# A change to a kernel

A Trainium2 kernel in raw Bass for eight cores. Each change is traced through the code before it is run; then its result is given, and at the end why.

## The inputs

From the reference program:

~~~python
kernel_name = 'mk_prb_d1_jaxref_2048_abe282'
def setup_inputs(seed: int = 0):
    np.random.seed(seed)
    _w = jnp.asarray
    def _L0_attn_setup():
        import jax, jax.numpy as jnp
        import numpy as np
        E, H, KVH, D = (2048, 16, 4, 128)
        HG, R, SYM, VAN = (12, 32, 4, 4)
        BASE = 10000
        EPS = 1e-06
        def _rms_norm(x, w):
            return x * jax.lax.rsqrt(jnp.mean(x * x, axis=-1, keepdims=True) + EPS) * w
        def _rotate_half(x):
            x1, x2 = jnp.split(x, 2, axis=-1)
            return jnp.concatenate([-x2, x1], axis=-1)
        def _rope(q, k):
            S = q.shape[2]
            inv_freq = 1.0 / BASE ** (jnp.arange(0, D, 2, dtype=jnp.float32) / D)
            t = jnp.arange(S, dtype=jnp.float32)
            freqs = jnp.outer(t, inv_freq)
            emb = jnp.concatenate([freqs, freqs], axis=-1)
            cos = jnp.cos(emb)[None, None].astype(q.dtype)
            sin = jnp.sin(emb)[None, None].astype(q.dtype)
            return (q * cos + _rotate_half(q) * sin, k * cos + _rotate_half(k) * sin)
        key = jax.random.key(seed)
        ks = jax.random.split(key, 9)
        B, S = (1, 2048)
        std = 0.02
        return {'x': jax.random.normal(ks[0], (B, S, E), jnp.float32), 'Wq': jax.random.normal(ks[1], (E, E), jnp.float32) * std, 'Wk': jax.random.normal(ks[2], (KVH * D, E), jnp.float32) * std, 'Wv': jax.random.normal(ks[3], (KVH * D, E), jnp.float32) * std, 'Wo': jax.random.normal(ks[4], (E, E), jnp.float32) * std, 'q_norm_w': jnp.ones((D,), jnp.float32), 'k_norm_w': jnp.ones((D,), jnp.float32), 'Wrq': jax.random.normal(ks[5], (HG * R, E), jnp.float32) * 0.01, 'Wrk': jax.random.normal(ks[6], (HG * R, E), jnp.float32) * 0.01, 'graph_scale': jax.random.normal(ks[7], (HG,), jnp.float32) * 0.1}
    _L0_attn_in = _L0_attn_setup()
    def _L0_ffn_setup():
        import jax, jax.numpy as jnp
        import numpy as np
        key = jax.random.key(seed)
        k1, k2, k3, k4, k5 = jax.random.split(key, 5)
        B, L, H, N = (2, 2048, 2048, 8192)
        x = jax.random.normal(k1, (B, L, H), dtype=jnp.float32)
        W0 = jax.random.normal(k2, (N, H), dtype=jnp.float32) * (1.0 / np.sqrt(H))
        bias0 = jax.random.normal(k3, (N,), dtype=jnp.float32) * 0.02
        W1 = jax.random.normal(k4, (H, N), dtype=jnp.float32) * (1.0 / np.sqrt(N))
        bias1 = jax.random.normal(k5, (H,), dtype=jnp.float32) * 0.02
        return {'x': x, 'W0': W0, 'bias0': bias0, 'W1': W1, 'bias1': bias1}
    _L0_ffn_in = _L0_ffn_setup()
    _d = {
        "L0_attn_x": _L0_attn_in["x"],
        "L0_attn_Wq": _L0_attn_in["Wq"],
        "L0_attn_Wk": _L0_attn_in["Wk"],
        "L0_attn_Wv": _L0_attn_in["Wv"],
        "L0_attn_Wo": _L0_attn_in["Wo"],
        "L0_attn_q_norm_w": _L0_attn_in["q_norm_w"],
        "L0_attn_k_norm_w": _L0_attn_in["k_norm_w"],
        "L0_attn_Wrq": _L0_attn_in["Wrq"],
        "L0_attn_Wrk": _L0_attn_in["Wrk"],
        "L0_attn_graph_scale": _L0_attn_in["graph_scale"],
        "L0_ffn_W0": _L0_ffn_in["W0"],
        "L0_ffn_bias0": _L0_ffn_in["bias0"],
        "L0_ffn_W1": _L0_ffn_in["W1"],
        "L0_ffn_bias1": _L0_ffn_in["bias1"],
    }
    _x0 = _d["L0_attn_x"]
    _d["L0_attn_x"] = jax.random.normal(jax.random.fold_in(jax.random.key(seed), 1), (8, 2048, 2048), dtype=_x0.dtype)
    del _x0
    return _d
~~~

## The kernel

This version passes the check below. Parts that the changes do not touch are left out, as marked.

~~~python
import contextlib
import numpy as np
import ml_dtypes
import concourse.bass as bass
import concourse.mybir as mybir
from concourse.bass_utils import run_bass_kernel_spmd
F32 = mybir.dt.float32
BF16 = mybir.dt.bfloat16
AF = mybir.ActivationFunctionType
ALU = mybir.AluOpType
AX = mybir.AxisListType
BFD = ml_dtypes.bfloat16
E = 2048
H = 16
KVH = 4
D = 128
HG = 12
SYM = 4
NEC = 16
WBS = 4
CBS = 8
LAG = 3
O_LAG = 17
INV_SQRT_D = float(1.0 / np.sqrt(np.float32(128.0)))
C_NEGC, C_EPSLN, C_EPSRMS, C_INV_E, C_INV_D, C_HALF, C_ZERO, C_ONE, C_NEGH, C_NEG1 = range(10)
class Use:
    def __init__(self, slot, load, released_by):
        self.slot = slot
        self.load = load
        self.released_by = released_by
def weight_plan(NN):
    load, held, done = [0] * (WBS + 3), [None] * (WBS + 3), {}
    plan = {}
    def use(key, slot):
        load[slot] += 1
        before = held[slot]
        done[key[0]] = done.get(key[0], 0) + 1
        held[slot] = (key[0], done[key[0]])
        plan[key] = Use(slot, 16 * load[slot], before)
# ... lines 40 to 55 left out
def build(S):
    NT = S // 128
    NSC = S // 512
    nc = bass.Bass("TRN2", target_bir_lowering=False)
    d_x = nc.dram_tensor("x", [S, E], F32, kind="ExternalInput").ap()
    d_xT = nc.dram_tensor("xT", [E, S], F32, kind="ExternalInput").ap()
    d_wq = nc.dram_tensor("wq", [H, 128, NEC, 128], F32, kind="ExternalInput").ap()
    d_wk = nc.dram_tensor("wk", [KVH, 128, NEC, 128], F32, kind="ExternalInput").ap()
    d_wv = nc.dram_tensor("wv", [128, 4, 4, 512], F32, kind="ExternalInput").ap()
    d_wrq = nc.dram_tensor("wrq", [3, 128, NEC, 128], F32, kind="ExternalInput").ap()
    d_wrk = nc.dram_tensor("wrk", [3, 128, NEC, 128], F32, kind="ExternalInput").ap()
    d_wo = nc.dram_tensor("wo", [16, 128, NEC, 128], F32, kind="ExternalInput").ap()
    d_w0 = nc.dram_tensor("w0", [64, 128, NEC, 128], F32, kind="ExternalInput").ap()
    d_w1 = nc.dram_tensor("w1", [16, 128, 64, 128], F32, kind="ExternalInput").ap()
    d_qnw = nc.dram_tensor("qnw", [128, 1], F32, kind="ExternalInput").ap()
    d_knw = nc.dram_tensor("knw", [128, 1], F32, kind="ExternalInput").ap()
    d_cos = nc.dram_tensor("costab", [128, S], F32, kind="ExternalInput").ap()
    d_sin = nc.dram_tensor("sintab", [128, S], F32, kind="ExternalInput").ap()
    d_rotm = nc.dram_tensor("rotm", [128, 128], BF16, kind="ExternalInput").ap()
    d_ident = nc.dram_tensor("ident", [128, 128], BF16, kind="ExternalInput").ap()
    d_mask = nc.dram_tensor("maskbuf", [128, 128], BF16, kind="ExternalInput").ap()
    d_gs = nc.dram_tensor("gs2", [128, 3], F32, kind="ExternalInput").ap()
    d_hm = nc.dram_tensor("headmask", [128, 4], F32, kind="ExternalInput").ap()
    d_b0 = nc.dram_tensor("b0r", [128, 64], F32, kind="ExternalInput").ap()
    d_b1 = nc.dram_tensor("b1r", [128, 16], F32, kind="ExternalInput").ap()
    d_cst = nc.dram_tensor("cst", [128, 10], F32, kind="ExternalInput").ap()
    d_onesm = nc.dram_tensor("onesm", [128, 128], BF16, kind="ExternalInput").ap()
    d_y1sp = nc.dram_tensor("y1sp", [E, S], BF16, kind="Internal").ap()
    d_xsp = nc.dram_tensor("xsp", [2, 128, NEC * 512], BF16, kind="Internal").ap()
    d_out = nc.dram_tensor("outT", [E, S], F32, kind="ExternalOutput").ap()
    NN = NSC * H
    KT_O = 0
    V_O = KT_O + 4 * S
    RSQ_O = V_O + NT * 512
    RSK_O = RSQ_O + 3 * S
    QT_O = RSK_O + 3 * S
    AT_O = QT_O + 4 * 512
    P_O = AT_O + 2 * 16 * 512
    WB_O = P_O + 4 * 2048
    TK_O = WB_O + WBS * 2048
    ARENA = 64 * 1024
    XS_O = V_O
    KQSQ_O = P_O
    KRAW_O = P_O + 3 * 512
    KT1_O = P_O + 6 * 512
    KT2_O = P_O + 9 * 512
    KLN_O = P_O + 10 * 512
    KRS_O = P_O + 12 * 512
    plan = weight_plan(NN)
    cx = contextlib.ExitStack()
    EC = cx.enter_context
    xnT = EC(nc.sbuf_tensor("xnT", [128, NEC * S], BF16))
    ar = EC(nc.sbuf_tensor("ar", [128, ARENA], BF16))
    xst = ar[:, XS_O:XS_O + 2 * 4096].bitcast(F32)
    tmp = EC(nc.sbuf_tensor("tmp", [128, 6 * 1024], BF16))
# ... lines 111 to 119 left out
    qln = tmp[:, 2048:3072].bitcast(F32)
    qrs = tmp[:, 3072:4096].bitcast(F32)
    y1s = [tmp[:, 4096 + i * 512:4096 + (i + 1) * 512] for i in range(4)]
    krs = ar[:, KRS_O:KRS_O + 2048].bitcast(F32)
    klnb = ar[:, KLN_O:KLN_O + 1024].bitcast(F32)
    cstS = EC(nc.sbuf_tensor("cstS", [128, 10], F32))
    qnwS = EC(nc.sbuf_tensor("qnwS", [128, 2], F32))
    knwS = EC(nc.sbuf_tensor("knwS", [128, 1], F32))
    hmS = EC(nc.sbuf_tensor("hmS", [128, 4], F32))
    gsS = EC(nc.sbuf_tensor("gsS", [128, 4], F32))
    b0S = EC(nc.sbuf_tensor("b0S", [128, 64], F32))
    b1S = EC(nc.sbuf_tensor("b1S", [128, 16], F32))
    lnS = EC(nc.sbuf_tensor("lnS", [128, 16], F32))
    rotmS = EC(nc.sbuf_tensor("rotmS", [128, 128], BF16))
    identS = EC(nc.sbuf_tensor("identS", [128, 128], BF16))
    onesmS = EC(nc.sbuf_tensor("onesmS", [128, 128], BF16))
    maskS = EC(nc.sbuf_tensor("maskS", [128, 128], BF16))
    statS = EC(nc.sbuf_tensor("statS", [128, 128], F32))
    scb = [EC(nc.psum_tensor("sc%d" % i, [128, 1024], F32)) for i in range(2)]
    ps = [scb[i // 2][:, i % 2 * 512:(i % 2 + 1) * 512] for i in range(4)]
    ps += [EC(nc.psum_tensor("ps%d" % i, [128, 512], F32))[:, :] for i in range(4, 8)]
    trb = [ps[i].bitcast(BF16) for i in (6, 7)]
    def sem(name):
        return EC(nc.semaphore(name))
# ... lines 144 to 161 left out
    s_xev = [sem("xn_first_half_evicted"), sem("xn_second_half_evicted")]
    s_gs = sem("gshalf_done")
    s_qw = sem("q_weight_scaled")
    s_kr = sem("kr_group_matmuls_done")
# ... lines 166 to 172 left out
    s_kt2 = sem("k_sin_product_done")
    s_rev = sem("r_evicted")
    s_vmm = sem("v_matmuls_done")
    s_vev = sem("v_evicted")
    s_qmm = sem("q_matmuls_done")
    s_qsq = sem("q_squares_done")
    s_dmm = sem("q_sumsq_matmul_done")
    s_qln = sem("q_log_done")
    s_qrs = sem("q_rms_factor_done")
    s_qraw = sem("q_scaled")
    s_qt1 = sem("q_cos_product_done")
    s_rot = sem("q_rot_matmul_done")
    s_qt2 = sem("q_sin_product_done")
    s_qT = sem("q_rope_done")
    s_kT = sem("k_rope_done")
    s_z = sem("head_rows_ready")
    s_sc = sem("score_piece_done")
    s_mall = sem("row_max_ready")
    s_max = sem("negated_max_ready")
    s_d = sem("max_step_ready")
    s_exp = sem("exp_done")
    s_w = sem("piece_weights_done")
    s_scl = sem("row_scaled")
    s_ptr = sem("p_batches_transposed")
    s_pev = sem("p_batches_evicted")
    s_av = sem("av_matmuls_done")
# ... lines 199 to 211 left out
    LN_SLOT = {0: 0, 2: 1, 4: 2, 6: 3}
    def xn(ec, t):
        return (t // 512) * NEC * 512 + ec * 512 + t % 512
    def slot_at(slot):
        return WB_O + slot * 2048 if slot < WBS else AT_O + (12288, 8192, 10240)[slot - WBS]
    def tab_at(i):
        return TK_O + i % 2 * 1024
    def pieces(u):
        out = []
        for r in range(2):
            L = 128 * (u // 32 * 4 + u % 2 * 2 + r + 1)
            if L <= 1024:
                out.append((r, 0, L))
            else:
                m = 512 if L <= 1280 else 1024
                out += [(r, 0, m), (r, m, L)]
        return out
    first_piece = [0]
    for u in range(2 * NN):
        first_piece.append(first_piece[-1] + len(pieces(u)))
    def row_len(u, r):
        return 128 * (u // 32 * 4 + u % 2 * 2 + r + 1)
    def p_at(u, r):
        if u < 32:
            return P_O + u % 4 * 1024 + r * 512
        if u < 64:
            return P_O + u % 4 * 2048 + r * 1024
        return u % 4 // 2 * 4096 + r * 2048 + (8192 if u % 2 else P_O)
    def p_in(u):
        return xnT if u >= 64 and u % 2 else ar
    def p_freed(u):
        if u >= 68 or 4 <= u < 32 or 36 <= u < 64:
            return u - 4
        return {32: 29, 33: 31, 64: 61, 66: 63}.get(u)
    def pt_of(v):
        w = row_len(v, 1) * 2 - 128
        if v < 32:
            o = P_O + 4096 + v % 4 * 1024
            return ar[:, o:o + w]
        o = v % 4 * 2048 if v < 64 else v % 2 * 4096
        return xnT[:, o:o + w]
    def pt_freed(v):
        if v >= 64:
            return {64: 62, 65: 64}.get(v, v - 1)
        return v - 3 if v % 32 >= 4 else 0
    def batches(v):
        return (row_len(v, 1) // 128 + 3) // 4
# ... lines 259 to 261 left out
    def by_vector(v, b):
        return v >= 64 and b == 1
    def batch_out(v, b):
        pt = pt_of(v)
        x, y = b * 1024, min(b * 1024 + 1024, row_len(v, 1) * 2 - 128)
        return pt[:, x:y], trb[1][:, 0:y - x]
    def stat(u, i, n=1, step=1):
        o = u % 4 * 32 + i
        return statS[:, o:o + n * step:step]
    def v_bank(tt):
        return ps[tt % 4] if tt < 4 else ps[6]
    def z_at(i):
        return (AT_O + 14336 if i < 16 else WB_O + 6144) + i % 4 * 512
    def z_head(i):
        return i // 16 * H + (i % 16 // 2 if i % 16 < 2 * SYM else i % 16 - SYM)
    def z_first(n):
        return n // H * 16 + (n % H * 2 if n % H < SYM else n % H + SYM)
    def o_bank(o):
        return ps[6] if o < 48 else ps[5 + o % 2]
    def wb(u, i):
        return ar[:, slot_at(u.slot) + i * 128:slot_at(u.slot) + (i + 1) * 128]
    def cring(n):
        return xnT[:, (n + 4) % CBS * 2048:((n + 4) % CBS + 1) * 2048]
    def released(u):
        stage, n = u.released_by
        if stage == "k":
            return s_kr, 30 + n
        if stage == "r":
            return s_kr, 35 + n
        if stage == "v":
            return s_vmm, 16
        return {"q": s_qmm, "o": s_omm}[stage], n
    def xn_half(t, half):
        o = t // 4 * NEC * 512 + half * 8 * 512
        return xnT[:, o:o + 8 * 512].rearrange("p (e t) -> p e t", t=512)[:, :, t % 4 * 128:t % 4 * 128 + 128]
    def ln_at(t):
        return t % 2 * 8
    def ffn_done(n):
        p, r = n // 128, n % 128
        if r < 64:
            return s_w0mm, 2 * (64 * p + r + 1)
        return s_w1blk, 64 * p + r - 63
    def sync_program(e):
        for t in range(NT):
            if t >= 2:
                e.wait_ge(s_norm, t - 1)
            e.dma_start(xst[:, t % 2 * 2048:(t % 2 + 1) * 2048],
                        d_x[t * 128:(t + 1) * 128, :]).then_inc(s_feed[t % 2], 16)
        for half in range(2):
            e.wait_ge(s_xev[half], NT)
        for c in range(2):
            e.dma_start(d_xsp[c, :, :], xnT[:, c * NEC * 512:(c + 1) * NEC * 512]).then_inc(s_xsp, 16)
        def out_tile(n):
            p, eoc, c = n // 32, n % 32 // 2, n % 2
            c += 2 * (1 - p)
            return slice(eoc * 128, (eoc + 1) * 128), slice(c * 512, (c + 1) * 512)
        def store(n):
            r, k = out_tile(n)
            e.wait_ge(s_f2, n + 1)
            e.dma_start(d_out[r, k], fst[:, 512 + n % 2 * 512:1024 + n % 2 * 512]).then_inc(s_out[n % 2], 16)
        e.wait_ge(s_y1ev, 64)
        for i in range(4):
# ... lines 324 to 340 left out
    def vector_program(e):
        step = 0
        def normalise(t):
# ... lines 344 to 346 left out
            if t >= 2:
                e.wait_ge(s_norm, t - 1)
            e.reduce_sum(lnS[:, a:a + 1], xs, axis=AX.X).then_inc(s_sum, 1)
            e.wait_ge(s_sum, t + 1)
            e.wait_ge(s_sq, t + 1)
            e.tensor_scalar(lnS[:, a + 2:a + 4], lnS[:, a:a + 2], 1.0 / 2048.0, None,
                            ALU.mult).then_inc(s_mom, 1)
            e.wait_ge(s_mom, t + 1)
            e.scalar_tensor_tensor(lnS[:, a + 4:a + 5], lnS[:, a + 2:a + 3], lnS[:, a + 2:a + 3],
                                   lnS[:, a + 3:a + 4], ALU.mult, ALU.subtract).then_inc(s_var, 1)
            e.wait_ge(s_rs, t + 1)
            if t >= 2:
                e.wait_ge(s_xtr, 2 * t - 2)
            e.tensor_scalar(xnr[t % 2], xs, lnS[:, a + 2:a + 3], lnS[:, a + 6:a + 7],
                            ALU.subtract, ALU.mult).then_inc(s_norm, 1)
        def evict_xn(t):
            e.wait_ge(s_xtr, 2 * t + 2)
            e.tensor_copy(xn_half(t, 1), trb[1].rearrange("p (e t) -> p e t", t=128)).then_inc(s_xev[1], 1)
        for t in range(4):
            normalise(t)
            if t:
                evict_xn(t - 1)
        evict_xn(3)
        e.wait_ge(s_const, 160)
        e.tensor_scalar(gsS[:, 3:4], gsS[:, 0:1], 0.5, None, ALU.mult).then_inc(s_gs, 1)
        e.tensor_scalar(qnwS[:, 1:2], qnwS[:, 0:1], INV_SQRT_D, None, ALU.mult).then_inc(s_qw, 1)
        for c in range(NSC):
            for s in range(10):
                if c < NSC - 1 and s in LN_SLOT:
                    normalise(4 * (c + 1) + LN_SLOT[s])
                if c < NSC - 1 and s - 3 in LN_SLOT:
                    evict_xn(4 * (c + 1) + LN_SLOT[s - 3])
                if 2 <= s <= 5:
                    k = s - 2
# ... lines 381 to 384 left out
                    if n >= 3:
                        e.wait_ge(s_krot, n - 2)
                        e.wait_ge(s_kt1, n - 2)
                    e.scalar_tensor_tensor(ar[:, raw:raw + 512], ps[(10 * c + k) % 4][:, :], knwS[:, 0:1],
                                           krs[:, n % 2 * 512:(n % 2 + 1) * 512],
                                           ALU.mult, ALU.mult).then_inc(s_kraw, 1)
                    e.wait_ge(s_kraw, n + 1)
                    if k == 0:
# ... lines 393 to 395 left out
                    e.tensor_tensor(ar[:, t1:t1 + 512], ar[:, raw:raw + 512],
                                    ar[:, tab_at(c):tab_at(c) + 512], ALU.mult).then_inc(s_kt1, 1)
                if 4 <= s <= 7:
                    k = s - 4
# ... lines 400 to 404 left out
                    e.tensor_tensor(ar[:, KT2_O:KT2_O + 512], ps[5],
                                    ar[:, tab_at(c) + 512:tab_at(c) + 1024],
                                    ALU.mult).then_inc(s_kt2, 1)
                    e.wait_ge(s_kt2, n + 1)
                    e.wait_ge(s_kt1, n + 1)
# ... lines 410 to 412 left out
        def scale_q(n):
            i = 4 + n // 16
            e.wait_ge(s_qrs, n + 1)
            if n:
                e.wait_ge(s_rot, n)
                e.wait_ge(s_qt1, n)
            e.scalar_tensor_tensor(qraw, ps[6], qnwS[:, 1:2], qrs, ALU.mult, ALU.mult).then_inc(s_qraw, 1)
            e.wait_ge(s_qraw, n + 1)
            if n % 16 == 0:
                e.wait_ge(s_tab[i % 2], 32 * (i // 2 + 1))
            if n:
                e.wait_ge(s_qT, n)
            e.tensor_tensor(qt1, qraw, ar[:, tab_at(i):tab_at(i) + 512], ALU.mult).then_inc(s_qt1, 1)
        def rotate_q(n):
            i = 4 + n // 16
            qo = QT_O + n % 4 * 512
            e.wait_ge(s_rot, n + 1)
            if n:
                e.wait_ge(s_qT, n)
            e.tensor_tensor(qt2, ps[5], ar[:, tab_at(i) + 512:tab_at(i) + 1024], ALU.mult).then_inc(s_qt2, 1)
            e.wait_ge(s_qt2, n + 1)
            e.wait_ge(s_qt1, n + 1)
            e.tensor_tensor(ar[:, qo:qo + 512], qt1, qt2, ALU.add).then_inc(s_qT, 1)
        def tiny(ins):
            nonlocal step
            ins.then_inc(s_dve, 1)
            step += 1
            e.wait_ge(s_dve, step)
# ... lines 441 to 453 left out
        def scale_row(u, r):
            L, p, t = row_len(u, r), p_at(u, r), p_in(u)
            m = pieces(u)[2 * r][2] if u >= 64 else L
            if m < L:
                e.tensor_scalar(t[:, p + m:p + L], t[:, p + m:p + L], stat(u, 27 + 2 * r), None, ALU.mult)
            e.tensor_scalar(t[:, p:p + m], t[:, p:p + m], stat(u, 26 + 2 * r), None, ALU.mult).then_inc(s_scl, 1)
        def evict_p(v, b):
            e.wait_ge(s_ptr, first_batch[v] + b + 1)
            if b == 1 and pt_freed(v):
                e.wait_ge(s_av, pt_freed(v))
            to, bank = batch_out(v, b)
            e.tensor_copy(to, bank).then_inc(s_pev, 1)
        e.wait_ge(s_qw, 1)
        scale_q(0)
# ... lines 468 to 470 left out
        for u in range(2 * NN):
# ... lines 472 to 475 left out
            for k, (r, a, b) in enumerate(cut):
                e.wait_ge(s_sc, pc + 1)
                e.tensor_reduce(stat(u, 2 * r + (a > 0)), scb[pc % 2][:, 0:b - a], axis=AX.X, op=ALU.max,
                                negate=True).then_inc(s_max, 1)
# ... lines 480 to 510 left out
        for n in range(64):
# ... lines 512 to 518 left out
            e.wait_ge(s_y1l[par], 16 * (n // 2 + 1))
            e.scalar_tensor_tensor(fst[:, 0:512], ps[4 + n % 4][:, :], b1S[:, eoc:eoc + 1],
                                   y1l[:, par * 512:(par + 1) * 512], ALU.add, ALU.add).then_inc(s_f1, 1)
            e.wait_ge(s_f1, n + 1)
# ... lines 523 to 528 left out
    def scalar_program(e):
# ... lines 530 to 536 left out
            e.activation(sqd, xst[:, f % 2 * 2048:(f % 2 + 1) * 2048], AF.Square,
                         accum_out=lnS[:, a + 1:a + 2]).then_inc(s_sq, 1)
            e.wait_ge(s_var, t + 1)
            e.activation(lnS[:, a + 5:a + 6], lnS[:, a + 4:a + 5], AF.Ln, bias=cstS[:, C_EPSLN:C_EPSLN + 1],
                         scale=cstS[:, C_NEG1:C_NEG1 + 1]).then_inc(s_lnl, 1)
            e.wait_ge(s_lnl, t + 1)
            e.activation(lnS[:, a + 6:a + 7], lnS[:, a + 5:a + 6], AF.Exp,
                         scale=cstS[:, C_NEGH:C_NEGH + 1]).then_inc(s_rs, 1)
        e.dma_start(cstS[:, :], d_cst[:, :]).then_inc(s_cst, 16)
        for dst, csrc in ((qnwS[:, 0:1], d_qnw), (knwS, d_knw), (gsS[:, 0:3], d_gs), (hmS, d_hm), (b0S, d_b0), (b1S, d_b1),
                          (rotmS, d_rotm), (identS, d_ident), (onesmS, d_onesm), (maskS, d_mask)):
            e.dma_start(dst[:, :], csrc[:, :]).then_inc(s_const, 16)
        e.wait_ge(s_cst, 16)
        def evict_xn(t):
            e.wait_ge(s_xtr, 2 * t + 1)
            e.activation(xn_half(t, 0), trb[0].rearrange("p (e t) -> p e t", t=128), AF.Copy).then_inc(s_xev[0], 1)
        for t in range(4):
            normalise(t)
            if t:
                evict_xn(t - 1)
        evict_xn(3)
        e.wait_ge(s_gs, 1)
        for c in range(NSC):
            for s in range(10):
# ... lines 561 to 577 left out
                                 scale=cstS[:, C_INV_D:C_INV_D + 1]).then_inc(s_kln, 1)
                    e.wait_ge(s_kln, n + 1)
                    if n >= 2:
                        e.wait_ge(s_kraw, n - 1)
                    e.activation(krs[:, n % 2 * 512:(n % 2 + 1) * 512], klnb, AF.Exp,
                                 scale=cstS[:, C_NEGH:C_NEGH + 1]).then_inc(s_krs, 1)
                if s >= 4:
                    i = s - 4
                    e.wait_ge(s_kr, 10 * c + s + 1)
                    if i < 3:
                        ro = RSQ_O + i * S + c * 512
                        e.activation(ar[:, ro:ro + 512], ps[(10 * c + s) % 4][:, :], AF.Copy).then_inc(s_rev, 1)
                    else:
                        ro = RSK_O + (i - 3) * S + c * 512
                        gcol = 3 if i == 3 else i - 3
                        e.activation(ar[:, ro:ro + 512], ps[(10 * c + s) % 4][:, :], AF.Identity,
                                     scale=gsS[:, gcol:gcol + 1]).then_inc(s_rev, 1)
        def evict_v(tt):
            e.wait_ge(s_vmm, tt + 1)
            if tt == 0:
                e.wait_ge(s_norm, NT)
            e.activation(ar[:, V_O + tt * 512:V_O + (tt + 1) * 512], v_bank(tt),
                         AF.Copy).then_inc(s_vev, 1)
        def square_q(n):
            e.wait_ge(s_qmm, n + 1)
            if n:
                e.wait_ge(s_dmm, n)
            else:
                e.wait_ge(s_xtr, 2 * NT)
            e.activation(qsq, ps[6], AF.Square).then_inc(s_qsq, 1)
        def rms_q(n):
            e.wait_ge(s_dmm, n + 1)
            if n:
                e.wait_ge(s_qrs, n)
            e.activation(qln, ps[5], AF.Ln, bias=cstS[:, C_EPSRMS:C_EPSRMS + 1],
                         scale=cstS[:, C_INV_D:C_INV_D + 1]).then_inc(s_qln, 1)
            e.wait_ge(s_qln, n + 1)
            if n:
                e.wait_ge(s_qraw, n)
            e.activation(qrs, qln, AF.Exp, scale=cstS[:, C_NEGH:C_NEGH + 1]).then_inc(s_qrs, 1)
        def evict_av(v):
            sc, h, pr = v // 32, v // 2 % 16, v % 2
            e.wait_ge(s_av, v + 1)
            if sc >= 2 and v % 32 == 0:
                e.wait_ge(s_omm, 16 * (sc - 1))
            ao = AT_O + sc % 2 * 8192 + h * 512 + pr * 256
            e.activation(ar[:, ao:ao + 256], ps[4][:, 0:256], AF.Copy).then_inc(s_aT, 1)
        def evict_y1(o):
            e.wait_ge(s_omm, o + 1)
            if o >= 4:
                e.wait_ge(s_y1st[o % 4], 16 * (o // 4))
            e.activation(y1s[o % 4], o_bank(o), AF.Copy).then_inc(s_y1ev, 1)
        def wait_for_p(u):
            if p_freed(u) is not None:
                e.wait_ge(s_ptr, first_batch[p_freed(u) + 1])
            elif u in (34, 35):
                e.wait_ge(s_av, 30 + 2 * (u - 34))
            elif u == 65:
                e.wait_ge(s_xsp, 32)
                e.wait_ge(s_qmm, 32)
        def evict_p(v, b):
            e.wait_ge(s_ptr, first_batch[v] + b + 1)
            if b == 0 and pt_freed(v):
                e.wait_ge(s_av, pt_freed(v))
            if v == 32 and b == 0:
                e.wait_ge(s_xsp, 32)
                e.wait_ge(s_qmm, 16)
            to, bank = batch_out(v, b)
            e.activation(to, bank, AF.Copy).then_inc(s_pev, 1)
        def gelu(p, j, half):
            if p and j % 16 == 0 and half == 0:
                e.wait_ge(s_w1blk, 64 - 3 + j // 16)
            g = (64 * p + j) * 2 + half
            e.wait_ge(s_w0mm, g + 1)
            e.activation(ar[:, j * 1024 + half * 512:j * 1024 + (half + 1) * 512], ps[g % 4],
                         AF.Gelu, bias=b0S[:, j:j + 1]).then_inc(s_gelu, 1)
        square_q(0)
        evict_v(0)
# ... lines 656 to 706 left out
    def tensor_program(e):
        e.wait_ge(s_const, 160)
        def bank_free(G):
            if G < 4:
                return
            c, s = (G - 4) // 10, (G - 4) % 10
            if G - 4 >= 40:
                e.wait_ge(s_vev, G - 43)
            elif s < 4:
                e.wait_ge(s_kraw, 4 * c + s + 1)
            else:
                e.wait_ge(s_rev, 6 * c + s - 3)
        def transpose_xn(t):
            e.wait_ge(s_norm, t + 1)
            for half in range(2):
                if t:
                    e.wait_ge(s_xev[half], t)
                for i in range(8):
                    ec = half * 8 + i
                    mm = e.transpose(trb[half][:, i * 128:(i + 1) * 128], xnr[t % 2][:, ec * 128:(ec + 1) * 128],
                                     identS[:, :])
                mm.then_inc(s_xtr, 1)
        for t in range(4):
            transpose_xn(t)
        for c in range(NSC):
            for half in range(2):
                e.wait_ge(s_xev[half], 4 * (c + 1))
            for s in range(10):
                G = 10 * c + s
# ... lines 736 to 741 left out
                for ec in range(NEC):
                    mm = e.matmul(ps[G % 4][:, :], ar[:, wo + ec * 128:wo + (ec + 1) * 128],
                                  xnT[:, xn(ec, c * 512):xn(ec, c * 512) + 512],
                                  start=(ec == 0), stop=(ec == NEC - 1))
                mm.then_inc(s_kr, 1)
                if 2 <= s <= 5:
                    n = 4 * c + s - 2
# ... lines 749 to 764 left out
        def value(tt):
# ... lines 766 to 769 left out
            if tt == 0:
                for i in range(4):
                    e.wait_ge(s_wload[i], plan[("v", i)].load)
            for ec in range(NEC):
                vo = WB_O + ec // 4 * 2048 + ec % 4 * 512
                mm = e.matmul(v_bank(tt), xnT[:, xn(ec, tt * 128):xn(ec, tt * 128) + 128],
                              ar[:, vo:vo + 512], start=(ec == 0), stop=(ec == NEC - 1))
            mm.then_inc(s_vmm, 1)
        def query(n, lo=0, hi=NEC):
            u, sc = plan[("q", n)], n // 16
            if lo == 0:
                e.wait_ge(s_wload[u.slot], u.load)
                if n:
                    e.wait_ge(s_qraw, n)
# ... lines 784 to 790 left out
            if hi == NEC:
                mm.then_inc(s_qmm, 1)
        def sum_q(n):
            e.wait_ge(s_qsq, n + 1)
            if n:
                e.wait_ge(s_qt2, n)
            else:
                e.wait_ge(s_kt2, 16)
            e.matmul(ps[5], onesmS[:, :], qsq, start=True, stop=True).then_inc(s_dmm, 1)
        def rot_q(n):
            e.wait_ge(s_qraw, n + 1)
            e.wait_ge(s_qln, n + 1)
            e.matmul(ps[5], rotmS[:, :], qraw, start=True, stop=True).then_inc(s_rot, 1)
        def output(o, lo=0, hi=NEC):
            u, sc = plan[("o", o)], o // 16
            if lo == 0:
                e.wait_ge(s_wload[u.slot], u.load)
                if o >= 48:
                    e.wait_ge(s_y1ev, o - 1)
                elif o:
                    e.wait_ge(s_y1ev, o)
                e.wait_ge(s_qraw, min(o + O_LAG + 3, NN))
                e.wait_ge(s_aT, 32 * (sc + 1))
            for ec in range(lo, hi):
                ao = AT_O + sc % 2 * 8192 + ec * 512
                mm = e.matmul(o_bank(o), wb(u, ec), ar[:, ao:ao + 512], start=(ec == 0), stop=(ec == NEC - 1))
            if hi == NEC:
                mm.then_inc(s_omm, 1)
        def scores(u, r, a, b, pc):
            n, sc, h = u // 2, u // 32, u // 2 % 16
            g, c = h // 4, h // 4
            last = b == row_len(u, r)
            so = (u % 2 * 2 + r) * 128
            qo = QT_O + n % 4 * 512 + so
            if pc >= 2:
                e.wait_ge(s_exp, pc - 1)
            if h < HG and a == 0 and r == 0 and u % 2 == 0:
                e.wait_ge(s_z, z_first(n + 1))
            for x in range(a, b, 512):
                y = min(x + 512, b)
                bank = scb[pc % 2][:, x - a:y - a]
                diag = last and y == b
                mm = e.matmul(bank, ar[:, qo:qo + 128], ar[:, KT_O + g * S + x:KT_O + g * S + y],
                              start=True, stop=(h >= HG and not diag))
                if diag:
                    mm = e.matmul(scb[pc % 2][:, y - a - 128:y - a], identS[:, :], maskS[:, :],
                                  start=False, stop=(h >= HG))
                if h < HG:
                    z = z_at(z_first(n)) + so
                    mm = e.matmul(bank, ar[:, z:z + 128], ar[:, RSK_O + c * S + x:RSK_O + c * S + y],
                                  start=False, stop=(h >= SYM))
                if h < SYM:
                    z = z_at(z_first(n) + 1) + so
                    mm = e.matmul(bank, ar[:, z:z + 128], ar[:, RSQ_O + c * S + x:RSQ_O + c * S + y],
                                  start=False, stop=True)
            mm.then_inc(s_sc, 1)
        def attend(v, part, parts):
            g, nt = v // 2 % 16 // 4, row_len(v, 1) // 128
            lo, hi = nt * part // parts, nt * (part + 1) // parts
            if part == 0:
                e.wait_ge(s_pev, first_batch[v + 1])
                if v:
                    e.wait_ge(s_aT, v)
            for tt in range(lo, hi):
                x = 0 if tt < nt - 1 else 128
                mm = e.matmul(ps[4][:, x:256], ar[:, V_O + tt * 512 + g * 128:V_O + tt * 512 + (g + 1) * 128],
                              pt_of(v)[:, tt * 256:(tt + 1) * 256 - x], start=(tt == 0), stop=(tt == nt - 1))
            if part == parts - 1:
                mm.then_inc(s_av, 1)
        def transpose_p(v, b):
            nt, B = row_len(v, 1) // 128, first_batch[v] + b
# ... lines 862 to 866 left out
            for tt in range(4 * b, min(4 * b + 4, nt)):
                for r in range(2):
                    if r == 1 or tt < nt - 1:
                        p = p_at(v, r) + tt * 128
                        mm = e.transpose(trb[1][:, o:o + 128], p_in(v)[:, p:p + 128], identS[:, :])
                        o += 128
            mm.then_inc(s_ptr, 1)
        def expand(p, j, halves=(0, 1)):
            w = 128 * p + j
            e.wait_ge(s_cload[w % CBS], 16 * (w // CBS + 1))
            for half in halves:
                g = (64 * p + j) * 2 + half
                if g >= 4:
                    e.wait_ge(s_gelu, g - 3)
                for ec in range(NEC):
                    mm = e.matmul(ps[g % 4], cring(w)[:, ec * 128:(ec + 1) * 128],
                                  xnT[:, xn(ec, (2 + half) * 512):xn(ec, (2 + half) * 512) + 512],
                                  start=(ec == 0), stop=(ec == NEC - 1))
                mm.then_inc(s_w0mm, 1)
        query(0)
        value(0)
# ... lines 888 to 895 left out
        e.wait_ge(s_kT, 16)
        e.wait_ge(s_rev, 24)
        pc = 0
        for u in range(2 * NN):
# ... lines 900 to 936 left out
        for p in range(2):
# ... lines 938 to 943 left out
            for eoc in range(16):
                n = 32 * p + 2 * eoc
                for q in range(4):
# ... lines 947 to 952 left out
                    for half in range(2):
# ... lines 954 to 958 left out
                        if q == 3 and half == 0:
                            mm.then_inc(s_w1mm, 1)
                    mm.then_inc(s_w1blk, 1)
    def gpsimd_program(e):
        uses = list(plan)
        def load(k):
            if k >= len(uses):
                return
            key = uses[k]
            u = plan[key]
            if key[0] == "v":
                src = d_wv[:, key[1], :, :]
            elif key[0] == "k":
                src = d_wk[key[1], :, :, :]
            else:
                src = {"q": d_wq, "o": d_wo}[key[0]][key[1] % 16, :, :, :]
            if u.released_by:
                free, value = released(u)
                e.wait_ge(free, value)
            e.dma_start(ar[:, slot_at(u.slot):slot_at(u.slot) + 2048], src).then_inc(s_wload[u.slot], 16)
        def ffn_load(n):
            r = n % 128
            src = d_w0[r, :, :, :] if r < 64 else d_w1[(r - 64) // 4, :, r % 4 * 16:(r % 4 + 1) * 16, :]
            if n >= CBS:
                free, value = ffn_done(n - CBS)
                e.wait_ge(free, value)
            e.dma_start(cring(n), src).then_inc(s_cload[n % CBS], 16)
        def tables(i):
            c, to = i % 4, tab_at(i)
            for src in (d_cos, d_sin):
                e.dma_start(ar[:, to:to + 512], src[:, c * 512:(c + 1) * 512]).then_inc(s_tab[i % 2], 16)
                to += 512
        def store_y1(o):
            e.wait_ge(s_y1ev, o + 1)
            e.dma_start(d_y1sp[o % 16 * 128:(o % 16 + 1) * 128, o // 16 * 512:(o // 16 + 1) * 512],
                        y1s[o % 4]).then_inc(s_y1st[o % 4], 16)
        def x_here(t):
            e.wait_ge(s_feed[t % 2], 16 * (t // 2 + 1))
        for k in range(4):
            x_here(k)
            load(k)
            if k == 1:
                tables(0)
        for i in range(6):
            x_here((3, 4, 4, 5, 5, 6)[i])
            src = d_wrq[i, :, :, :] if i < 3 else d_wrk[i - 3, :, :, :]
            e.dma_start(ar[:, AT_O + i * 2048:AT_O + (i + 1) * 2048], src).then_inc(s_rload[i], 16)
        tables(1)
        load(8)
        for i in range(2, 5):
            e.wait_ge(s_kT, 4 * (i - 1))
            tables(i)
        for k in range(4, 8):
            load(k)
        load(9)
        load(10)
        e.wait_ge(s_kT, 16)
        tables(5)
        def head_rows(n):
            c, j, i = n % H // 4, n % H % 4, z_first(n)
            for x, ro in enumerate((RSQ_O, RSK_O) if n % H < SYM else (RSQ_O,)):
                if i + x >= 4:
                    e.wait_ge(s_sc, first_piece[2 * z_head(i + x - 4) + 2])
                if i + x == 16:
                    e.wait_ge(s_vmm, NT)
                o = ro + c * S + n // H * 512
                z = z_at(i + x)
                e.tensor_scalar(ar[:, z:z + 512], ar[:, o:o + 512], hmS[:, j:j + 1], None,
                                ALU.mult).then_inc(s_z, 1)
        e.wait_ge(s_rev, 24)
        head_rows(0)
        load(11)
        k = 12
        for n in range(NN):
            if n + 1 < NN and (n + 1) % H < HG:
                head_rows(n + 1)
            if n in (18, 34):
                e.wait_ge(s_qT, n - 2)
                tables(6 + n // 34)
            if n < 12:
                load(k)
                k += 1
            if n == 12:
                for i in range(3):
                    load(k)
                    k += 1
            if H <= n + 2 < NN:
                load(k)
                k += 1
            if n >= O_LAG:
                load(k)
                k += 1
            if n > O_LAG:
# ... lines 1052 to 1069 left out
    with cx:
        block = EC(nc.Block())
        block.sync(sync_program)
        block.vector(vector_program)
# ... lines 1074 to 1077 left out
def _colblocks(WT, nb):
    K, N = WT.shape
    assert N == nb * 128
    return np.ascontiguousarray(WT.reshape(K // 128, 128, nb, 128).transpose(2, 1, 0, 3))
def _host_inputs(S, L0_attn_Wq, L0_attn_Wk, L0_attn_Wv, L0_attn_Wo,
                 L0_attn_q_norm_w, L0_attn_k_norm_w, L0_attn_Wrq, L0_attn_Wrk,
                 L0_attn_graph_scale, L0_ffn_W0, L0_ffn_bias0, L0_ffn_W1,
                 L0_ffn_bias1):
    f32 = np.float32
    base = {}
    base["wq"] = _colblocks(np.ascontiguousarray(L0_attn_Wq.T), 16)
    base["wk"] = _colblocks(np.ascontiguousarray(L0_attn_Wk.T), 4)
    base["wv"] = np.ascontiguousarray(
        np.ascontiguousarray(L0_attn_Wv.T).reshape(4, 4, 128, 512).transpose(2, 0, 1, 3))
    base["wrq"] = _colblocks(np.ascontiguousarray(L0_attn_Wrq.T), 3)
    base["wrk"] = _colblocks(np.ascontiguousarray(L0_attn_Wrk.T), 3)
    base["wo"] = _colblocks(np.ascontiguousarray(L0_attn_Wo.T), 16)
    base["w0"] = _colblocks(np.ascontiguousarray(L0_ffn_W0.T), 64)
    base["w1"] = _colblocks(np.ascontiguousarray(L0_ffn_W1.T), 16)
    qw = np.asarray(L0_attn_q_norm_w, f32)
    kw = np.asarray(L0_attn_k_norm_w, f32)
    base["qnw"] = np.ascontiguousarray(qw.reshape(128, 1))
    base["knw"] = np.ascontiguousarray(kw.reshape(128, 1))
    expnt = np.arange(0, 128, 2, dtype=f32) / f32(128.0)
    invf = (f32(1.0) / np.power(f32(10000.0), expnt)).astype(f32)
    t = np.arange(S, dtype=f32)
    freqs = np.outer(t, invf).astype(f32)
    emb = np.concatenate([freqs, freqs], axis=1)
    base["costab"] = np.ascontiguousarray(np.cos(emb).T.astype(f32))
    base["sintab"] = np.ascontiguousarray(np.sin(emb).T.astype(f32))
    rotm = np.zeros((128, 128), np.float32)
    for d in range(64):
        rotm[d + 64, d] = -1.0
        rotm[d, d + 64] = 1.0
    base["rotm"] = rotm.astype(BFD)
    base["ident"] = np.eye(128, dtype=BFD)
    mp = np.arange(128)[:, None]
    mm_ = np.arange(128)[None, :]
    base["maskbuf"] = np.where(mm_ <= mp, 0.0, -1e30).astype(BFD)
    gs = np.asarray(L0_attn_graph_scale, f32)
    gs2 = np.zeros((128, 3), f32)
    for c in range(3):
        gs2[:, c] = gs[4 * c + np.arange(128) // 32]
    base["gs2"] = gs2
    base["headmask"] = (np.arange(128)[:, None] // 32 == np.arange(4)[None, :]).astype(f32)
    base["b0r"] = np.ascontiguousarray(np.asarray(L0_ffn_bias0, f32).reshape(64, 128).T)
    base["b1r"] = np.ascontiguousarray(np.asarray(L0_ffn_bias1, f32).reshape(16, 128).T)
    cst = np.zeros((128, 10), f32)
    cst[:, 1] = 1e-5
    cst[:, 2] = 1e-6
    cst[:, 3] = 1.0 / 2048.0
    cst[:, 4] = 1.0 / 128.0
    cst[:, 5] = 0.5
# ... lines 1131 to 1133 left out
    cst[:, 9] = -1.0
    base["cst"] = cst
    base["onesm"] = np.ones((128, 128), BFD)
    return base
def kernel(L0_attn_x, L0_attn_Wq, L0_attn_Wk, L0_attn_Wv, L0_attn_Wo,
           L0_attn_q_norm_w, L0_attn_k_norm_w, L0_attn_Wrq, L0_attn_Wrk,
           L0_attn_graph_scale, L0_ffn_W0, L0_ffn_bias0, L0_ffn_W1, L0_ffn_bias1):
    S = L0_attn_x.shape[1]
    base = _host_inputs(S, L0_attn_Wq, L0_attn_Wk, L0_attn_Wv, L0_attn_Wo,
                        L0_attn_q_norm_w, L0_attn_k_norm_w, L0_attn_Wrq,
                        L0_attn_Wrk, L0_attn_graph_scale, L0_ffn_W0,
                        L0_ffn_bias0, L0_ffn_W1, L0_ffn_bias1)
    nc = build(S)
    B = L0_attn_x.shape[0]
# ... lines 1148 to 1158 left out
~~~

## The check

Each version is built for the chip and then run in the instruction-level simulator with its race detector on. The run must end, and the outputs must be finite and agree with the reference within bounds. A version can fail by a data race, a semaphore race, a deadlock, NaN or inf, wrong values, a read of memory that it has not written, or a refusal by the build. The simulator fills memory that was never written with NaN and refuses most reads of bytes that still belong to an earlier tile. The race detector takes semaphore waits and drains, with what follows from them, as order. Queue order serves between TensorE's matmuls and transposes, except in the row-tile case below; on another engine it does not order a compute instruction's write after an earlier compute instruction's read, whatever the distance. It also counts as data races, when nothing orders them, two engines on one PSUM bank and 32-partition quadrant, reads included; two matmuls from different row tiles of one tiling mode into one bank and quadrant; and two Pool instructions in which different Q7 cores both read or both write the same 16 partitions, the cores being counted from each operand's start partition. A wait on an engine's compute instruction covers its earlier compute instructions. Most reads of SBUF or PSUM bytes last written under another tensor's name are refused, padding included.

## Change 1, to the kernel above

~~~diff
--- before.py
+++ after.py
@@ -74,7 +74,7 @@
     d_rotm = nc.dram_tensor("rotm", [128, 128], BF16, kind="ExternalInput").ap()
     d_ident = nc.dram_tensor("ident", [128, 128], BF16, kind="ExternalInput").ap()
     d_mask = nc.dram_tensor("maskbuf", [128, 128], BF16, kind="ExternalInput").ap()
-    d_gs = nc.dram_tensor("gs2", [128, 3], F32, kind="ExternalInput").ap()
+    d_gs = nc.dram_tensor("gs2", [128, 4], F32, kind="ExternalInput").ap()
     d_hm = nc.dram_tensor("headmask", [128, 4], F32, kind="ExternalInput").ap()
     d_b0 = nc.dram_tensor("b0r", [128, 64], F32, kind="ExternalInput").ap()
     d_b1 = nc.dram_tensor("b1r", [128, 16], F32, kind="ExternalInput").ap()
@@ -126,7 +126,7 @@
     qnwS = EC(nc.sbuf_tensor("qnwS", [128, 2], F32))
     knwS = EC(nc.sbuf_tensor("knwS", [128, 1], F32))
     hmS = EC(nc.sbuf_tensor("hmS", [128, 4], F32))
-    gsS = EC(nc.sbuf_tensor("gsS", [128, 4], F32))
+    gsS = EC(nc.sbuf_tensor("gsS", [128, 6], F32))
     b0S = EC(nc.sbuf_tensor("b0S", [128, 64], F32))
     b1S = EC(nc.sbuf_tensor("b1S", [128, 16], F32))
     lnS = EC(nc.sbuf_tensor("lnS", [128, 16], F32))
@@ -186,6 +186,8 @@
     s_qT = sem("q_rope_done")
     s_kT = sem("k_rope_done")
     s_z = sem("head_rows_ready")
+    s_zm = sem("pair_rows_cleared")
+    s_zd = [sem("even_pair_rows_copied"), sem("odd_pair_rows_copied")]
     s_sc = sem("score_piece_done")
     s_mall = sem("row_max_ready")
     s_max = sem("negated_max_ready")
@@ -270,12 +272,18 @@
         return statS[:, o:o + n * step:step]
     def v_bank(tt):
         return ps[tt % 4] if tt < 4 else ps[6]
-    def z_at(i):
-        return (AT_O + 14336 if i < 16 else WB_O + 6144) + i % 4 * 512
-    def z_head(i):
-        return i // 16 * H + (i % 16 // 2 if i % 16 < 2 * SYM else i % 16 - SYM)
-    def z_first(n):
-        return n // H * 16 + (n % H * 2 if n % H < SYM else n % H + SYM)
+    def z_at(n):
+        h = n % H
+        return (AT_O + 14336 if n < H else WB_O + 6144) + (h % 2 + (0 if h < SYM else 2)) * 512
+    def z_before(n):
+        h = n % H
+        if h % HG >= 2 and h not in (4, 5):
+            return n - 2
+        return n - H + (2 if h < SYM else 6) if n >= 2 * H else None
+    def rk_at(h):
+        if h < SYM:
+            return RSQ_O if h < 2 else RSK_O
+        return RSK_O + h // 4 * S
     def o_bank(o):
         return ps[6] if o < 48 else ps[5 + o % 2]
     def wb(u, i):
@@ -311,6 +319,17 @@
             e.wait_ge(s_xev[half], NT)
         for c in range(2):
             e.dma_start(d_xsp[c, :, :], xnT[:, c * NEC * 512:(c + 1) * NEC * 512]).then_inc(s_xsp, 16)
+        e.wait_ge(s_rev, 24)
+        for n in range(NN):
+            h = n % H
+            if h < SYM:
+                e.wait_ge(s_zm, 2 if n < H else 4)
+                if z_before(n) is not None:
+                    e.wait_ge(s_sc, first_piece[2 * z_before(n) + 2])
+                a, o = h % 2 * 64, rk_at(h) + n // H * 512
+                for to, at in ((a, a + 32), (a + 32, a)):
+                    e.dma_start(ar[to:to + 32, z_at(n):z_at(n) + 512],
+                                ar[at:at + 32, o:o + 512]).then_inc(s_zd[h % 2], 16)
         def out_tile(n):
             p, eoc, c = n // 32, n % 32 // 2, n % 2
             c += 2 * (1 - p)
@@ -368,7 +387,7 @@
                 evict_xn(t - 1)
         evict_xn(3)
         e.wait_ge(s_const, 160)
-        e.tensor_scalar(gsS[:, 3:4], gsS[:, 0:1], 0.5, None, ALU.mult).then_inc(s_gs, 1)
+        e.tensor_scalar(gsS[:, 4:6], gsS[:, 0:4:3], 0.5, None, ALU.mult).then_inc(s_gs, 1)
         e.tensor_scalar(qnwS[:, 1:2], qnwS[:, 0:1], INV_SQRT_D, None, ALU.mult).then_inc(s_qw, 1)
         for c in range(NSC):
             for s in range(10):
@@ -543,7 +562,7 @@
             e.activation(lnS[:, a + 6:a + 7], lnS[:, a + 5:a + 6], AF.Exp,
                          scale=cstS[:, C_NEGH:C_NEGH + 1]).then_inc(s_rs, 1)
         e.dma_start(cstS[:, :], d_cst[:, :]).then_inc(s_cst, 16)
-        for dst, csrc in ((qnwS[:, 0:1], d_qnw), (knwS, d_knw), (gsS[:, 0:3], d_gs), (hmS, d_hm), (b0S, d_b0), (b1S, d_b1),
+        for dst, csrc in ((qnwS[:, 0:1], d_qnw), (knwS, d_knw), (gsS[:, 0:4], d_gs), (hmS, d_hm), (b0S, d_b0), (b1S, d_b1),
                           (rotmS, d_rotm), (identS, d_ident), (onesmS, d_onesm), (maskS, d_mask)):
             e.dma_start(dst[:, :], csrc[:, :]).then_inc(s_const, 16)
         e.wait_ge(s_cst, 16)
@@ -584,12 +603,11 @@
                 if s >= 4:
                     i = s - 4
                     e.wait_ge(s_kr, 10 * c + s + 1)
-                    if i < 3:
-                        ro = RSQ_O + i * S + c * 512
+                    ro = (RSQ_O if i < 3 else RSK_O) + i % 3 * S + c * 512
+                    if i in (1, 2):
                         e.activation(ar[:, ro:ro + 512], ps[(10 * c + s) % 4][:, :], AF.Copy).then_inc(s_rev, 1)
                     else:
-                        ro = RSK_O + (i - 3) * S + c * 512
-                        gcol = 3 if i == 3 else i - 3
+                        gcol = {0: 4, 3: 5}.get(i, i - 3)
                         e.activation(ar[:, ro:ro + 512], ps[(10 * c + s) % 4][:, :], AF.Identity,
                                      scale=gsS[:, gcol:gcol + 1]).then_inc(s_rev, 1)
         def evict_v(tt):
@@ -818,14 +836,17 @@
                 mm.then_inc(s_omm, 1)
         def scores(u, r, a, b, pc):
             n, sc, h = u // 2, u // 32, u // 2 % 16
-            g, c = h // 4, h // 4
+            g = h // 4
             last = b == row_len(u, r)
             so = (u % 2 * 2 + r) * 128
             qo = QT_O + n % 4 * 512 + so
             if pc >= 2:
                 e.wait_ge(s_exp, pc - 1)
             if h < HG and a == 0 and r == 0 and u % 2 == 0:
-                e.wait_ge(s_z, z_first(n + 1))
+                if h < SYM:
+                    e.wait_ge(s_zd[h % 2], 32 * (sc * 2 + h // 2 + 1))
+                else:
+                    e.wait_ge(s_z, sc * (HG - SYM) + h - SYM + 1)
             for x in range(a, b, 512):
                 y = min(x + 512, b)
                 bank = scb[pc % 2][:, x - a:y - a]
@@ -836,12 +857,8 @@
                     mm = e.matmul(scb[pc % 2][:, y - a - 128:y - a], identS[:, :], maskS[:, :],
                                   start=False, stop=(h >= HG))
                 if h < HG:
-                    z = z_at(z_first(n)) + so
-                    mm = e.matmul(bank, ar[:, z:z + 128], ar[:, RSK_O + c * S + x:RSK_O + c * S + y],
-                                  start=False, stop=(h >= SYM))
-                if h < SYM:
-                    z = z_at(z_first(n) + 1) + so
-                    mm = e.matmul(bank, ar[:, z:z + 128], ar[:, RSQ_O + c * S + x:RSQ_O + c * S + y],
+                    z = z_at(n) + so
+                    mm = e.matmul(bank, ar[:, z:z + 128], ar[:, rk_at(h) + x:rk_at(h) + y],
                                   start=False, stop=True)
             mm.then_inc(s_sc, 1)
         def attend(v, part, parts):
@@ -1014,23 +1031,26 @@
         load(10)
         e.wait_ge(s_kT, 16)
         tables(5)
+        def clear_pairs(n):
+            for j in range(2):
+                rows = slice(64 * (1 - j), 64 * (1 - j) + 64)
+                e.memset(ar[rows, z_at(n + j):z_at(n + j) + 512], 0.0).then_inc(s_zm, 1)
         def head_rows(n):
-            c, j, i = n % H // 4, n % H % 4, z_first(n)
-            for x, ro in enumerate((RSQ_O, RSK_O) if n % H < SYM else (RSQ_O,)):
-                if i + x >= 4:
-                    e.wait_ge(s_sc, first_piece[2 * z_head(i + x - 4) + 2])
-                if i + x == 16:
-                    e.wait_ge(s_vmm, NT)
-                o = ro + c * S + n // H * 512
-                z = z_at(i + x)
-                e.tensor_scalar(ar[:, z:z + 512], ar[:, o:o + 512], hmS[:, j:j + 1], None,
-                                ALU.mult).then_inc(s_z, 1)
+            h = n % H
+            if z_before(n) is not None:
+                e.wait_ge(s_sc, first_piece[2 * z_before(n) + 2])
+            o = RSQ_O + h // 4 * S + n // H * 512
+            e.tensor_scalar(ar[:, z_at(n):z_at(n) + 512], ar[:, o:o + 512], hmS[:, h % 4:h % 4 + 1], None,
+                            ALU.mult).then_inc(s_z, 1)
+        clear_pairs(0)
+        load(11)
         e.wait_ge(s_rev, 24)
-        head_rows(0)
-        load(11)
         k = 12
         for n in range(NN):
-            if n + 1 < NN and (n + 1) % H < HG:
+            if n == 13:
+                e.wait_ge(s_vmm, NT)
+                clear_pairs(H)
+            if SYM <= (n + 1) % H < HG:
                 head_rows(n + 1)
             if n in (18, 34):
                 e.wait_ge(s_qT, n - 2)
@@ -1089,8 +1109,12 @@
     base["wk"] = _colblocks(np.ascontiguousarray(L0_attn_Wk.T), 4)
     base["wv"] = np.ascontiguousarray(
         np.ascontiguousarray(L0_attn_Wv.T).reshape(4, 4, 128, 512).transpose(2, 0, 1, 3))
-    base["wrq"] = _colblocks(np.ascontiguousarray(L0_attn_Wrq.T), 3)
-    base["wrk"] = _colblocks(np.ascontiguousarray(L0_attn_Wrk.T), 3)
+    wrq, wrk = np.array(L0_attn_Wrq.T), np.array(L0_attn_Wrk.T)
+    pairs = np.stack([wrk[:, :128].reshape(E, SYM, 32), wrq[:, :128].reshape(E, SYM, 32)], axis=2)
+    wrq[:, :128] = pairs[:, :2].reshape(E, 128)
+    wrk[:, :128] = pairs[:, 2:].reshape(E, 128)
+    base["wrq"] = _colblocks(wrq, 3)
+    base["wrk"] = _colblocks(wrk, 3)
     base["wo"] = _colblocks(np.ascontiguousarray(L0_attn_Wo.T), 16)
     base["w0"] = _colblocks(np.ascontiguousarray(L0_ffn_W0.T), 64)
     base["w1"] = _colblocks(np.ascontiguousarray(L0_ffn_W1.T), 16)
@@ -1115,9 +1139,13 @@
     mm_ = np.arange(128)[None, :]
     base["maskbuf"] = np.where(mm_ <= mp, 0.0, -1e30).astype(BFD)
     gs = np.asarray(L0_attn_graph_scale, f32)
-    gs2 = np.zeros((128, 3), f32)
-    for c in range(3):
+    gs2 = np.zeros((128, 4), f32)
+    for c in (1, 2):
         gs2[:, c] = gs[4 * c + np.arange(128) // 32]
+    pair = np.arange(128) // 64
+    rk = np.arange(128) // 32 % 2 == 0
+    gs2[:, 0] = np.where(rk, gs[pair], 2.0)
+    gs2[:, 3] = np.where(rk, gs[2 + pair], 2.0)
     base["gs2"] = gs2
     base["headmask"] = (np.arange(128)[:, None] // 32 == np.arange(4)[None, :]).astype(f32)
     base["b0r"] = np.ascontiguousarray(np.asarray(L0_ffn_bias0, f32).reshape(64, 128).T)
~~~

### Trace

1. The hunks in order:
   - `d_gs` goes from 3 to 4 columns, and `gsS` from 4 to 6.
   - New semaphores `s_zm` and `s_zd[0..1]`.
   - `z_at`, `z_before` and `rk_at` replace `z_at(i)`, `z_head` and `z_first`.
   - `sync_program` gains a loop of SBUF-to-SBUF DMAs into z rows.
   - VectorE halves columns 0 and 3 of `gsS` into 4:6.
   - The ScalarE const DMA takes `gsS[:, 0:4]`.
   - The r eviction scales i=0 with column 4 and i=3 with column 5.
   - `scores` waits on `s_zd` or `s_z` and issues one low-rank matmul for every h < HG.
   - Pool gains `clear_pairs`, a shorter `head_rows`, and `load(11)` before the `s_rev` wait.
   - Host: `wrq`/`wrk` chunk 0 repacked, `gs2` refilled.

2. Host packing. `pairs` is (E,4,2,32), holding rk then rq per head. `wrq` chunk 0 becomes rk0,rq0,rk1,rq1; `wrk` chunk 0 becomes rk2,rq2,rk3,rq3. `gs2[:,0]` has gs[0] on rows 0-31, 2.0 on 32-63, gs[1] on 64-95, 2.0 on 96-127; column 3 does the same with gs[2], gs[3]. After `0.5` the rk rows carry gs/2 and the rq rows 1.0. `gsS[:, 0:4:3]` names columns 0 and 3, two elements, matching `4:6`.

3. Scale columns. `{0: 4, 3: 5}.get(i, i - 3)` gives 4, 5, then 1 and 2 for i=4,5. Those hold gs of heads 4-7 and 8-11, as before. i=1,2 remain Copy. ScalarE reads columns 1 and 2 after `s_gs`; VectorE incremented it after `s_const` 160. There are still ten const DMAs, so 160 stands.

4. Product for h=0. z rows 0-31 come from rows 32-63 (rq0), and rows 32-63 from 0-31 (gs/2·rk0). The moving operand at `RSQ_O` has gs/2·rk0 on 0-31 and rq0 on 32-63. The sum is rq·(gs/2)rk + (gs/2)rk·rq, the two terms of the old pair of matmuls. h=3 has a=64 and `rk_at`=`RSK_O`, rows 64-127: rk3,rq3. The other 64 rows meet zeros. For h=4..11, `RSK_O + h // 4 * S` is the old address. The last matmul has `stop=True`, and earlier stops depend on `h >= HG`, so the group closes once.

5. Are the zero rows written before they are read? `clear_pairs(0)` clears rows 64-127 of slot 0 and 0-63 of slot 1 at `AT_O + 14336`, giving `s_zm`=2. Sync waits `2 if n < H else 4` before its DMAs, and TensorE waits for the DMAs. The clears precede the reads by that chain. DMA rows for even heads are 0-63 and for odd heads 64-127, disjoint from the clears, so later heads keep the zeros.

6. Slot reuse. n=0,1 have no predecessor. n=2 waits `first_piece[2]`, head 0's scores; n=3 waits head 1. n=4,5 take slots 2,3 fresh, and n=6 waits head 4. n=16 uses `WB_O + 6144`, fresh after `s_zm` 4. n=32 waits 32-16+2=18, the last user of slot 0; n=36 waits 26 (h=10, slot 2). n=51 waits 49. Each matches the slot's last reader.

7. `s_zd` counts: head 0 waits 32, head 2 64, head 16 96, head 50 256. The skill page on DMA warns that two DMAs sharing a semaphore can fill each other's count. Both DMAs of one head are awaited in full. Could head 16's increments meet head 2's wait for 64? They need `s_zm` 4, which Pool gives after `head_rows(6)` waited for head 4's scores, so TensorE had passed heads 2 and 3. Likewise n=2's DMAs follow head 0's scores.

8. `s_z`: eight increments per sc, heads 4-11; TensorE waits `sc * 8 + h - 3`. Head 11 waits 8, head 20 waits 9. The lost bound `n + 1 < NN` matters only at n=63, where 64 % 16 = 0 fails `SYM <=`.

9. Is `WB_O + 6144` free at n=13? It is weight slot 3, last known user `("v", 3)`. `e.wait_ge(s_vmm, NT)` precedes the clear, the same wait the removed `i + x == 16` branch had. head 20's Pool write and the sync DMAs at n=16 follow it. Part of `weight_plan` is left out; the old wait names no q user of slot 3. The AT z region ends at AT_O+16384, above slot 4 (12288-14336) and the r weights (below 12288).

10. Deadlock? Sync now stays in its loop until head 49's scores, then waits `s_y1ev` 64, which is later still; the `s_xsp` stores are issued beforehand. Pool's `load(11)` moves ahead of `s_rev` 24; if it waits for query(0), that is issued by TensorE before its own `s_rev` wait. The n=13 wait needs only value tiles, which need no later Pool load in printed lines. No cycle appears.

11. Pool cores. The clears start at partitions 64 and 0, so cores 0-3 write rows 64-127, while `head_rows` writes those rows with cores 4-7. The bytes are disjoint, though the check speaks of partitions. Is an order present? `clear_pairs(0)` to `head_rows(4)`: the q loads in between wait on `s_qmm`; a query issued after head 0's scores carries the chain `s_zm`, `s_zd`, TensorE. `head_rows(11)` to `clear_pairs(H)`: `s_vmm` 16 carries it if value(15) follows head 11's scores. TensorE's loop placement is left out, so this cannot be settled, and no printed line shows a conflict on the same bytes. The two clears touch different partition halves.

12. Operand legality. HWDGE copies bf16 to bf16 without a cast; partition starts 0, 32, 64, 96 go through dim 0. Memset is in SBUF on Pool. `gsS` grows by 8 bytes a partition. The visible tensors are 65536 + 131072 + 12288, plus 2020 for the small ones: 210916 against about 212800. Lines 111-119 are left out, but an 8-byte growth of a fitting kernel leaves about 2 KiB.

13. s_rev for DMA reads. Sync waits `s_rev` 24 = 4 x 6 evictions before reading RSQ/RSK; TensorE keeps its own wait of 24. `head_rows` comes after Pool's.

14. Weighing: values, counts and slot lifetimes agree. The riskiest new access is the pair copy into rows beside the Pool clears; `e.wait_ge(s_zm, 2 if n < H else 4)` with the `s_zd` wait closes it. The residual doubt is the Pool core rule of step 11. The forecast is a pass.

Verdict before the run: it passes the check (chance of passing: 76 in 100).

### Result

The version passed the check. It also gave the right result on a Trainium2 chip.

## Why change 1 passed

A near version failed with a semaphore race:

~~~text
SemaphoreRace: PE (I-9639) waits for semaphore $167 pair_rows_copied >= 32, which can be met by SP (I-82) (incremented it to 16), SP (I-83) (incremented it to 32) and also by SP (I-85) (incremented it to 48), SP (I-86) (incremented it to 64): on hardware the wait may pass after either.
~~~

From that version to this one:

~~~diff
--- before.py
+++ after.py
@@ -188,5 +188,5 @@
     s_z = sem("head_rows_ready")
     s_zm = sem("pair_rows_cleared")
-    s_zd = sem("pair_rows_copied")
+    s_zd = [sem("even_pair_rows_copied"), sem("odd_pair_rows_copied")]
     s_sc = sem("score_piece_done")
     s_mall = sem("row_max_ready")
@@ -330,5 +330,5 @@
                 for to, at in ((a, a + 32), (a + 32, a)):
                     e.dma_start(ar[to:to + 32, z_at(n):z_at(n) + 512],
-                                ar[at:at + 32, o:o + 512]).then_inc(s_zd, 16)
+                                ar[at:at + 32, o:o + 512]).then_inc(s_zd[h % 2], 16)
         def out_tile(n):
             p, eoc, c = n // 32, n % 32 // 2, n % 2
@@ -845,5 +845,5 @@
             if h < HG and a == 0 and r == 0 and u % 2 == 0:
                 if h < SYM:
-                    e.wait_ge(s_zd, 32 * (sc * SYM + h + 1))
+                    e.wait_ge(s_zd[h % 2], 32 * (sc * 2 + h // 2 + 1))
                 else:
                     e.wait_ge(s_z, sc * (HG - SYM) + h - SYM + 1)
~~~

The easiest place to break is the count that releases a head's matmuls while the next head's copies are already in flight. Heads 0 and 1 use different slots, and `z_before(0)` and `z_before(1)` are both None, so after `s_zm` 2 nothing holds head 1's two copies back from head 0's scores.

In the near version both heads incremented one `s_zd`. The message shows the wait for 32 met by I-82 and I-83, which bring the count to 16 and 32, and also by I-85 and I-86, which bring it to 48 and 64. The loop issues two copies a head in head order, so the first two are head 0's and the next two head 1's. The DMA skill page supplies the rule: DMAs finish on engines independently, so two in flight on one semaphore can fill each other's count.

`.then_inc(s_zd[h % 2], 16)` separates them. On the even semaphore the next increments after 32 belong to head 2, whose copies wait for head 0's scores through `z_before`, and those scores come after the wait for 32. Head 16 has no `z_before`, but its `s_zm` 4 follows `head_rows(11)`, which waits for head 9's scores. Head 32 waits for head 18, the last earlier even-semaphore user; head 33 waits for head 19. The two copies of one head share a count safely, because the wait asks for both.

The trace in hindsight. The forecast was right. Step 7 decided it: it tested the shared-count warning and closed it with head 2 behind head 0 and head 16 behind `s_zm` 4. It left unsaid that head 1's copies sit on the other semaphore, the point of the near version.

Step 12 is false in "plus 2020 for the small ones: 210916": the printed small tensors add to 2012 bytes, giving 210908.

Step 11 left the Pool core question open; the pass settles that the detector finds no race between clears and `head_rows`, without showing which order or rule spares them. Steps 9 and 10 rested partly on left-out `weight_plan` and program lines, and step 12 on lines 111-119; the build and the run settle all three.

To carry over. When DMA copies for several slots signal by count, list the next DMAs on the same semaphore after each wait's target and find the line that holds them until that wait has passed or until the copies it counts have completed; slots used for the first time have no reuse wait to do it.
